# A change to a kernel

A Trainium2 kernel in raw Bass. Each change is traced through the code before it is run; then its result is given, and at the end why.

## The inputs

From the reference program:

~~~python
kernel_name = 'mk_xattn_ffn_d1_seqx_r4_b34ea5'
~~~

The reference program's inputs, by name, type and shape:

~~~text
x: float32 [8, 256, 256]
ctx_1024: float32 [8, 77, 256]
L0_xattn_ln_gamma: float32 [256]
L0_xattn_ln_beta: float32 [256]
L0_xattn_w_q: float32 [256, 1024]
L0_xattn_w_kv: float32 [256, 2048]
L0_xattn_w_out: float32 [1024, 256]
L0_xattn_b_out: float32 [256]
L0_xattn_gate: float32 [1]
L0_ffn_w_gate: int32 [768, 256]
L0_ffn_w_up: int32 [768, 256]
L0_ffn_w_down: int32 [256, 768]
~~~

## The kernel

This version passes the check below. Parts that the changes do not touch are left out, as marked.

~~~python
from contextlib import ExitStack
import concourse.bass as bass
from concourse import mybir
F32 = mybir.dt.float32
F32R = mybir.dt.float32r
I32 = mybir.dt.int32
ACT = mybir.ActivationFunctionType
ALU = mybir.AluOpType
AXIS_X = mybir.AxisListType.X
P = 128
BANK = 512
HEADS = 16
EPS = 1e-5
RSQRT_SEED = 0x5F3759DF
# ... lines 15 to 26 stand in the diff
POOL_START = "XS F0 F1 F2 Ta X Tb P0 P1".split()
ACT_TS = "1 3 5 6 8 10 12 13 15".split()
STATS_AFTER = "k2 w0 w1 k3 k4 w2 t2 t3".split()
# ... lines 30 to 36 stand in the diff
                     w_gate, w_up, w_down, out):
    B, S, D = x.shape
    K = ctx_in.shape[1]
    INNER = w_q.shape[1]
    DH = INNER // HEADS
    HID = w_gate.shape[0]
    DC = D // P
    NT = S // P
    IC = INNER // P
    FC = HID // P
# ... lines 47 to 49 left out
    CR = B * K
    RC = (CR + P - 1) // P
    HALF = B // 2
    HC = HALF * K
# ... lines 54 to 56 left out
    BK = HB * K
    Q = NT * P
# ... lines 59 to 61 left out
    LN_STEPS = 2 + 9
# ... lines 63 to 68 left out
    whole, weights_in, parts_in, before_loop = ExitStack(), ExitStack(), ExitStack(), ExitStack()
    with whole:
        def sem(name):
            return whole.enter_context(nc.semaphore(name))
        def sb(name, shape, dt=F32, where=whole):
            return where.enter_context(nc.sbuf_tensor(name, shape, dt))
# ... lines 75 to 78 left out
        ident = sb("ident", [P, P])
# ... lines 80 to 102 left out
        wg = sb("wg", [P, DC, HID], F32R)
        wu = sb("wu", [P, DC, HID], F32R)
        wd = sb("wd", [P, FC, D], F32R)
# ... lines 106 to 140 left out
        h_hi = sb("h_hi", [P, FC, Q], F32R)
        h_lo = sb("h_lo", [P, FC, Q], F32R)
        x1_hat = sb("x1_hat", [P, NT, D])
        x2_hi = sb("x2_hi", [P, DC, Q], F32R)
        x2_lo = sb("x2_lo", [P, DC, Q], F32R)
# ... lines 146 to 148 left out
        stream = sb("stream", [P, 2, NT, D])
        tanh_g = sb("tanh_g", [P, 2, Q])
        hid = sb("hid", [P, 2, Q])
        stats = sb("stats", [P, NT, 6])
        mv = sb("mv", [P, NT, 2])
        var_eps = sb("var_eps", [P, NT])
        rstd = sb("rstd", [P, NT])
        tmp = sb("tmp", [P, NT])
        spare = sb("spare", [P, 1])
        ps = whole.enter_context(nc.psum_tensor("ps", [P, 8, BANK], F32))
        ps_p = ps[:, 4:6, :]
        s_in = {n: sem(f"in_{n}") for n in "wq wv wo wg wu wd small".split()}
# ... lines 161 to 170 left out
        s_float = [sem(f"{n}_made_float") for n in ("wg", "wu", "wd")]
        s_large = [sem(f"largest_of_{n}") for n in ("wg", "wu", "wd")]
        s_row, s_rows = sem("largest_of_a_partition"), sem("largest_of_partitions_transposed")
        s_flag = sem("inexact_flag_step")
        s_wf = [sem(f"{n}_in_place") for n in ("wg", "wu", "wd")]
        s_tgate, s_bias = sem("tanh_gate_ready"), sem("bias_ready")
        s_stat, s_aggr, s_ln = sem("x_stats_done"), sem("x_aggr_done"), sem("x_norm_step")
        xln_in, xres_in, v_in, y_out = sem("xln_in"), sem("xres_in"), sem("v_in"), sem("y_out")
        scores_done, pt_done, pv_done = sem("scores_done"), sem("pt_done"), sem("pv_done")
        xt_done, x2t_done, gu_done = sem("xt_done"), sem("x2t_done"), sem("gu_done")
        down_done, proj_done = sem("down_done"), sem("proj_done")
        max_done, sub_done, sum_done, rec_done = sem("max_done"), sem("sub_done"), sem("sum_done"), sem("rec_done")
        olo_done, x2lo_done, gated, hid_done = sem("olo_done"), sem("x2lo_done"), sem("gated"), sem("hid_done")
        x1_done, stat_done, ln_step, x1hat_done = sem("x1_done"), sem("stat_done"), sem("ln_step"), sem("x1hat_done")
        aggr_done, spare_cleared = sem("aggr_done"), sem("spare_cleared")
        consts_set = sem("consts_set")
        xhat_done, y_done = sem("xhat_done"), sem("y_done")
        exp_done, pt_copied, ohi_done = sem("exp_done"), sem("pt_copied"), sem("ohi_done")
        thi_done, tanh_done, hhi_done = sem("thi_done"), sem("tanh_done"), sem("hhi_done")
        x2hi_done, xn_done, xnhi_done = sem("x2hi_done"), sem("xn_done"), sem("xnhi_done")
        probs_done, tlo_done, hlo_done = sem("probs_done"), sem("tlo_done"), sem("hlo_done")
        xres_biased, xnlo_done = sem("xres_biased"), sem("xnlo_done")
        shared = [n for n in PE_ORDER if n in ("X1T", "XT", "G0", "G1", "G2", "G3", "G4", "G5", "D0", "D1", "O0", "O1")]
        bank = {n: MISC_BANKS[i % len(MISC_BANKS)] for i, n in enumerate(shared)}
        def last_user(b, name):
            at = shared.index(name) - len(MISC_BANKS)
# ... lines 197 to 230 left out
        def banks_of(n):
# ... lines 232 to 234 left out
            if j[0] == "k":
                at = 2 * ((j[1] + 1) % 3)
# ... lines 237 to 239 left out
            if j[0] == "t":
                at = 2 * ((n - first_t) % 4)
                return [at, at + 1]
            if j[0] == "v":
                at = V_BANKS[n - first_v]
                return [other if at is None else at]
            return [bank[{m: n for n, m in stand_in.items()}[n]]]
        def job_of(token):
            if token[0] == "v":
                return first_v + int(token[1:])
        act_t = {first_t + i for i in range(4 * IC) if str(i % 16) in ACT_TS}
        both = [n for n in range(first_t)]
        act_jobs = both + sorted(act_t) + [job_of(s) for s in ACT_START if job_of(s) is not None]
        dve_jobs = both + [n for n in range(first_t, first_v) if n not in act_t]
        dve_jobs += [job_of(s) for s in DVE_START if job_of(s) is not None]
        dve_jobs += [copied_at[s] for s in DVE_ORDER if s in copied_at]
        by_act = {n: i + 1 for i, n in enumerate(act_jobs)}
        by_dve = {n: i + 1 for i, n in enumerate(dve_jobs)}
        holder, before = {}, []
        for n in range(len(jobs)):
            before.append(sorted({holder[k] for k in banks_of(n) if k in holder}))
            holder.update({k: n for k in banks_of(n)})
        def evacuated(eng, n):
            if n in by_act:
                eng.wait_ge(s_act, by_act[n])
            if n in by_dve:
                eng.wait_ge(s_dve, by_dve[n])
        turn_parity = [0]
        def residual_of(b, ago=0):
            return stream[:, (turn_parity[0] + ago) % 2]
        def x_room(b):
            return x_ln[:] if b == 0 else x_rooms[:, (b - 1) % 4 * NT:((b - 1) % 4 + 1) * NT, :]
        def score_bank(b, u, r):
            return SCORE_BANKS[(2 * NU * b + 2 * u + r) % len(SCORE_BANKS)]
        def last(b):
            return isinstance(b, int) and b == B
        def hid_of(b, f):
            return t_all[:, 0, f, 0:Q] if last(b) else hid[:, f % 2, :]
        def tanh_of(b, f):
# ... lines 279 to 284 stand in the diff
            j, b = jobs[n], banks_of(n)[0]
            if j[0] == "ctx":
                return ps[:, b, 0:DC * P].rearrange("p (c r) -> p c r", c=DC)[:, :, 0:rows(j[1])]
            if j[0] == "v":
                return ps[0:rows(j[1]), b, :]
            if j[0] == "k":
                return ps[:, b:b + 2, 0:HC]
            if j[0] == "t":
                return ps[:, b:b + 2, 0:HC].rearrange("p e (b k) -> p e b k", k=K)
            return ps[:, b, :].rearrange("p (c r) -> p c r", c=2)
        def v_slot(r):
            return r if r < VS else VS - 2
        def target(n):
# ... lines 298 to 300 left out
            if j[0] == "wg":
# ... lines 302 to 318 left out
        def rsqrt(step, r, v, half, tmp):
            tt = nc.gpsimd.tensor_tensor
            n = v.shape[1]
            step(tt(half, v, consts[:, 1, 0:n], ALU.mult))
            step(nc.gpsimd.tensor_scalar(r.bitcast(I32), v.bitcast(I32), -0.5, RSQRT_SEED, ALU.mult, ALU.add))
            for _ in range(3):
                step(tt(tmp, r, r, ALU.mult))
                step(tt(tmp, tmp, half, ALU.mult))
                step(tt(tmp, tmp, consts[:, 2, 0:n], ALU.add))
                step(tt(r, tmp, r, ALU.mult))
        def start(order, stages):
            for name in order:
                part, fn, *args = stages.get(name, (None, None))
                if part == "start":
                    fn(*args)
                elif part == "next":
# ... lines 335 to 344 stand in the diff
                    fn(b, *args)
                if part == "ffn" and ffn:
                    fn(b, *args)
                if part == "ffn" and not ffn and "fill" in stages:
                    stages["fill"](name)
                if part == "next" and nxt:
# ... lines 351 to 361 stand in the diff
            def weights_in_place(i):
                if i == 1:
                    sp.wait_ge(s_wol, 1)
                if i == 2:
                    sp.wait_ge(s_ln, 2 * X_STEPS)
                for f in range(FC // 2):
                    evacuated(sp, first_f + i * FC // 2 + f)
                sp.dma_start((wg, wu, wd)[i][:].bitcast(F32), (wg_t, wu_t, wd_t)[i][:]).then_inc(s_wf[i], 16)
            def load_res(b):
# ... lines 371 to 376 left out
                sp.dma_start(residual_of(b), x_dram[:, b]).then_inc(xres_in, 16)
# ... lines 378 to 381 left out
            def store(b):
                if last(b):
                    for t in range(NT):
                        sp.wait_ge(y_done, NT * (b - 1) + t + 1)
                        sp.dma_start(out_dram[:, b - 1, t], residual_of(b, 1)[:, t]).then_inc(y_out, 16)
                    return
                sp.wait_ge(y_done, NT * b)
                sp.dma_start(out_dram[:, b - 1], residual_of(b, 1)).then_inc(y_out, 16)
# ... lines 390 to 415 left out
            for name, raw, w in (("wg", wg_raw, w_gate), ("wu", wu_raw, w_up), ("wd", wd_raw, w_down)):
                sp.dma_start(raw[:].bitcast(I32), w.rearrange("(r p) n -> p r n", p=P)).then_inc(s_in[name], 16)
# ... lines 418 to 423 left out
            sp.dma_start(bias[:], b_out.rearrange("(a n) -> a n", a=1).to_broadcast([P, D])).then_inc(s_in["small"], 16)
            for b in range(5, B):
# ... lines 426 to 433 left out
                sp.dma_start(v_scratch[r * P:r * P + rows(r), :],
                             v_out[0:rows(r), v_slot(r), :]).then_inc(s_vrow[r], 16)
                if r == 1:
                    sp.wait_ge(s_vrow[0], 16)
                    load_v(0)
            stages = {"RES": ("now", load_res), "LN": ("next", lambda n: load_ln(n + 1)),
# ... lines 440 to 445 stand in the diff
            mm = nc.tensor.matmul
            def job(n):
                j = jobs[n]
                kind = j[0]
                for m in before[n]:
                    evacuated(pe, m)
                if n >= first_f:
                    claim(0, {m: s for s, m in stand_in.items()}[n])
                    pe.wait_ge(xn_done, DC)
                o = psum_of(n)
                if kind == "ctx":
# ... lines 457 to 459 left out
                    for c in range(DC):
                        ins = nc.tensor.transpose(o[:, c, :], ctx_raw[0:m, j[1], c * P:(c + 1) * P], ident[0:m, 0:m])
                if kind == "k":
# ... lines 463 to 466 left out
                    for n2 in range(2):
# ... lines 468 to 470 left out
                        for c in range(DC):
                            mm(o[:, n2, :], wk_hi[:, c, ws], ct_hi[:, c, cols], start=c == 0, stop=False)
                            mm(o[:, n2, :], wk_hi[:, c, ws], ct_lo[:, c, cols], start=False, stop=False)
                            ins = mm(o[:, n2, :], wk_lo[:, c, ws], ct_hi[:, c, cols], start=False, stop=c == DC - 1)
                if kind == "wq":
                    if j[1] == 0:
                        pe.wait_ge(s_in["wq"], 16)
                    for a in range(2):
                        i = 2 * j[1] + a
                        for c in range(DC):
                            ins = nc.tensor.transpose(o[:, a, c * P:(c + 1) * P],
                                                      wq_raw[:, c, i * P:(i + 1) * P], ident[:])
                if kind == "t":
# ... lines 484 to 490 left out
                    for at, (w, k) in enumerate(terms):
                        for e in range(2):
                            ds = slice(e * DH, (e + 1) * DH)
                            ins = mm(ps[:, banks_of(n)[e], 0:HC], w[ds, i, ws], k[ds, i, cols],
                                     start=at == 0, stop=at == len(terms) - 1)
                if kind == "v":
# ... lines 497 to 500 left out
                    for c in range(DC):
                        mm(o, ct_hi[:, c, rs], wv_hi[:, c, cols], start=c == 0, stop=False)
                        mm(o, ct_hi[:, c, rs], wv_lo[:, c, cols], start=False, stop=False)
                        ins = mm(o, ct_lo[:, c, rs], wv_hi[:, c, cols], start=False, stop=c == DC - 1)
                if kind in ("wg", "wu", "wd"):
# ... lines 506 to 510 left out
                    for a in range(2):
                        for c in range(2):
                            if kind == "wd":
                                f = 2 * j[1] + a
                                ins = nc.tensor.transpose(o[:, a, c * P:(c + 1) * P],
                                                          wd_raw[:, c, f * P:(f + 1) * P], ident[:])
                            else:
                                raw = wg_raw if kind == "wg" else wu_raw
                                ins = nc.tensor.transpose(o[:, c, a * P:(a + 1) * P],
                                                          raw[:, 2 * j[1] + a, c * P:(c + 1) * P], ident[:])
                ins.then_inc(s_job, 1)
            def warm_up(at, times):
                for _ in range(times):
                    mm(ps[:, at, 0:P], ident[:], ident[:], start=True, stop=True)
            def transpose_largest():
                pe.wait_ge(s_row, 1)
                pe.wait_ge(xn_done, DC)
                nc.tensor.transpose(ps[0:1, bank["XT"], 0:P], largest_row[:], ident[:]).then_inc(s_rows, 1)
# ... lines 529 to 534 left out
            def claim(b, name):
                if isinstance(b, int) and b < 0:
                    return
                user = last_user(b, name)
                if user:
                    pe.wait_ge(*user)
            def scores(b, u):
# ... lines 542 to 551 left out
                for r in range(2):
# ... lines 553 to 563 left out
                    for c in range(DC):
                        ins = mm(o, xn_lo[:, c, qs], t_hi[:, c, cols], start=False, stop=c == DC - 1)
                    ins.then_inc(scores_done, 1)
            def transpose_probs(b, g, t):
# ... lines 568 to 572 left out
                for q in range(2):
# ... lines 574 to 578 left out
                    for h in range(HB):
                        hh = q * HB + h
                        ins = nc.tensor.transpose(ps_p[0:K, m % 2, h * P:(h + 1) * P],
                                                  probs[:, u, hh * K:(hh + 1) * K], ident[:])
                    ins.then_inc(pt_done, 1)
            def values(b, g):
# ... lines 585 to 587 left out
                for i in range(2):
                    for pair in range(2):
                        for e in range(2):
                            h = 4 * i + 2 * pair + e
                            gh = g * HG + h
                            ins = mm(ps_p[e * DH:(e + 1) * DH, i, pair * Q:(pair + 1) * Q],
                                     v[:, gh * DH:(gh + 1) * DH], pt[:, h, :], start=True, stop=True)
                    ins.then_inc(pv_done, 1)
            def transpose_x(n):
                pe.wait_ge(xhat_done, NT * (n + 1))
                if isinstance(n, int) and n == 0:
                    evacuated(pe, last_t)
                if isinstance(n, int) and n == 1:
                    pe.wait_ge(s_flag, 1)
                claim(n - 1, "XT")
                for c in range(DC):
                    for t in range(NT):
                        ins = nc.tensor.transpose(ps[:, bank["XT"], c * Q + t * P:c * Q + (t + 1) * P],
# ... lines 606 to 621 stand in the diff
                if f == 0:
# ... lines 623 to 630 stand in the diff
                    for x2 in (x2_hi, x2_lo):
                        if f == 0 and at == 0 and x2 is x2_lo:
                            pe.wait_ge(x2lo_done, b)
                        for c in range(DC):
# ... lines 635 to 655 stand in the diff
                o = ps[:, bank[f"D{t}"], 0:D]
                ts = slice(t * P, (t + 1) * P)
                for f in range(FC):
                    if t == 0:
                        pe.wait_ge(hhi_done, FC * (b - 1) + f + 1)
                    mm(o, whole(h_hi[:, f, ts], general), whole(wd[:, f, :], general), start=f == 0, stop=False)
                    if t == 0:
                        pe.wait_ge(hlo_done, FC * (b - 1) + f + 1)
                    ins = mm(o, whole(h_lo[:, f, ts], general), whole(wd[:, f, :], general), start=False, stop=f == FC - 1)
                ins.then_inc(down_done, 1)
            def project(b, t):
                if isinstance(b, int) and b == 0 and t == 0:
                    pe.wait_ge(s_wol, 1)
                claim(b, f"O{t}")
                o = ps[:, bank[f"O{t}"], 0:D]
                ts = slice(t * P, (t + 1) * P)
                for i in range(IC):
                    if t == 0 and i % 2 == 0:
                        pe.wait_ge(ohi_done, NU * b + i // 2 + 1)
                    mm(o, o_hi[:, i, ts], wo_hi[:, i, :], start=i == 0, stop=False)
                    mm(o, o_hi[:, i, ts], wo_lo[:, i, :], start=False, stop=False)
                    if t == 0 and i % 2 == 0:
                        pe.wait_ge(olo_done, NU * b + i // 2 + 1)
                    ins = mm(o, o_lo[:, i, ts], wo_hi[:, i, :], start=False, stop=i == IC - 1)
                ins.then_inc(proj_done, 1)
            def stages_of(general):
                stages = {"X1T": ("ffn", transpose_x1), "XT": ("next", transpose_x)}
                for u in range(NU):
                    stages[f"S{u}"] = ("next" if u < HOISTED else "now", scores, u)
                    stages[f"T{u}"] = ("now", transpose_probs, u // NT, u % NT)
                for t in range(NT):
                    stages[f"V{t}"] = ("now", values, t)
                    stages[f"D{t}"] = ("ffn", down, t, general)
                    stages[f"O{t}"] = ("now", project, t)
# ... lines 690 to 695 stand in the diff
            pe.wait_ge(s_flag, 2)
# ... lines 697 to 706 stand in the diff
                act.wait_ge(s_job, n + 1)
                if n < first_t:
                    for part in parts(n):
                        ins = nc.scalar.copy(part[1], part[0])
                    ins.then_inc(s_act, 1)
                else:
                    if jobs[n][0] == "v" and jobs[n][1] == VS:
                        act.wait_ge(s_vrow[v_slot(VS)], 16)
                    nc.scalar.copy(target(n), psum_of(n)).then_inc(s_act, 1)
            def wk_part(i):
                cols = slice(WK_AT[i] * P, WK_AT[i + 1] * P)
                act.wait_ge(s_wk[WK_AT[i] * WP // IC], 16)
                nc.scalar.copy(wk_hi[:, :, cols], wk_raw[:, :, cols]).then_inc(s_wkh, 1)
            def wout_hi():
                act.wait_ge(s_in["wo"], 16)
                act.wait_ge(s_job, last_v + 1)
                nc.scalar.copy(wo_hi[:], wo_raw[:]).then_inc(s_woh, 1)
# ... lines 724 to 732 left out
            def tanh_of_gate():
                act.wait_ge(s_in["small"], 64)
                nc.scalar.activation(tgate[:], tgate[:], ACT.Tanh).then_inc(s_tgate, 1)
            def exponentials(b, u):
                act.wait_ge(sub_done, 2 * (NU * b + u + 1))
                nc.scalar.activation(probs[:, u, :], probs[:, u, :], ACT.Exp, scale=SCALE).then_inc(exp_done, 1)
# ... lines 739 to 762 left out
            def split_t(n, g):
# ... lines 764 to 770 left out
                nc.scalar.copy(t_hi[:, :, g * GK:(g + 1) * GK],
                               t_all[:, :, n, g * GK:(g + 1) * GK]).then_inc(thi_done, 1)
            def affine_x(n):
# ... lines 774 to 779 left out
                for c in range(DC):
                    nc.scalar.activation(xn[:, c, :], ps[:, bank["XT"], c * Q:(c + 1) * Q], ACT.Identity,
                                         scale=gamma[:, c:c + 1], bias=beta[:, c:c + 1]).then_inc(xn_done, 1)
                act.wait_ge(xn_done, DC * (n + 1))
                if not (isinstance(n, int) and n == 0):
                    act.wait_ge(scores_done, 2 * NU * n)
                nc.scalar.copy(xn_hi[:], xn[:]).then_inc(xnhi_done, 1)
# ... lines 787 to 795 stand in the diff
            def split_h(b, f):
                act.wait_ge(hid_done, FC * (b - 1) + f + 1)
                nc.scalar.copy(h_hi[:, f, :], hid_of(b, f)).then_inc(hhi_done, 1)
            stages = {"X1": ("ffn", split_x2), "X": ("next", affine_x),
                      "Ta": ("next", split_t, 0), "Tb": ("next", split_t, 1)}
            for u in range(NU):
                stages[f"E{u}"] = ("next" if u < HOISTED else "now", exponentials, u)
                stages[f"C{u}"] = ("now", copy_pt, u // NT, u % NT)
            for g in range(2):
                stages[f"O{g}"] = ("now", copy_o, g)
# ... lines 806 to 815 stand in the diff
            pool.wait_ge(s_ident0, 1)
            nc.gpsimd.affine_select(out=ident[:], in_=ident[:], compare_op=ALU.not_equal, fill=1.0,
                                    base=0, pattern=[[-1, P]], channel_multiplier=1).then_inc(s_ident, 1)
            for i, value in enumerate((EPS, -0.5, 1.5)):
                nc.gpsimd.memset(consts[:, i, :], value).then_inc(consts_set, 1)
            for i in range(len(WK_AT) - 1):
                cols = slice(WK_AT[i] * P, WK_AT[i + 1] * P)
                pool.wait_ge(s_wkh, i + 1)
                nc.gpsimd.tensor_tensor(wk_lo[:, :, cols], wk_raw[:, :, cols], wk_hi[:, :, cols].bitcast(F32),
                                        ALU.subtract).then_inc(s_wkl, 1)
# ... lines 826 to 828 left out
            nc.gpsimd.tensor_tensor(wv_lo, wv_raw[:], wv_hi.bitcast(F32), ALU.subtract).then_inc(s_wvl, 1)
            steps = [0]
            def step(ins):
                steps[0] += 1
                ins.then_inc(s_ln, 1)
                if steps[0] % X_STEPS > 0:
                    pool.wait_ge(s_ln, steps[0])
            def x_scales(first, end):
                pool.wait_ge(consts_set, 3)
                pool.wait_ge(s_aggr, NT * end)
                at = slice(NT * first, NT * end)
# ... lines 840 to 843 left out
            def to_float(i):
                name, raw = (("wg", wg_raw), ("wu", wu_raw), ("wd", wd_raw))[i]
                pool.wait_ge(s_in[name], 16)
                nc.gpsimd.tensor_copy(raw[:], raw[:].bitcast(I32)).then_inc(s_float[i], 1)
            def wout_lo():
                pool.wait_ge(s_woh, 1)
                nc.gpsimd.tensor_tensor(wo_lo[:], wo_raw[:], wo_hi[:].bitcast(F32), ALU.subtract).then_inc(s_wol, 1)
            def normalise(b, u):
                pool.wait_ge(rec_done, NU * b + u + 1)
                p = probs[:, u, :].rearrange("p (h k) -> p h k", k=K)
                nc.gpsimd.tensor_tensor(p, p, total[:, u, :].unsqueeze(2).to_broadcast([P, HG, K]),
                                        ALU.mult).then_inc(probs_done, 1)
            def split_t(n, g):
                pool.wait_ge(thi_done, 2 * n + g + 1)
                cols = slice(g * GK, (g + 1) * GK)
                nc.gpsimd.tensor_tensor(t_lo[:, :, cols], t_all[:, :, n, cols], t_hi[:, :, cols].bitcast(F32),
                                        ALU.subtract).then_inc(tlo_done, 1)
            def split_xn(n):
                pool.wait_ge(xnhi_done, n + 1)
                nc.gpsimd.tensor_tensor(xn_lo[:], xn[:], xn_hi[:].bitcast(F32), ALU.subtract).then_inc(xnlo_done, 1)
            def split_h(b, f):
# ... lines 865 to 870 stand in the diff
                pool.wait_ge(xres_in, 16 * (b + 1))
                nc.gpsimd.tensor_tensor(residual_of(b), residual_of(b), bias[:].unsqueeze(1).to_broadcast([P, NT, D]),
                                        ALU.add).then_inc(xres_biased, 1)
            stages = {"Ta": ("next", split_t, 0), "Tb": ("next", split_t, 1), "B": ("now", bias_x),
                      "X": ("next", split_xn)}
            for u in range(NU):
# ... lines 877 to 889 stand in the diff
                dve.wait_ge(s_job, n + 1)
                if n < first_t:
                    dve.wait_ge(s_act, by_act[n])
                    for psum, hi, lo in parts(n):
                        ins = nc.vector.tensor_tensor(lo, psum, hi.bitcast(F32), ALU.subtract)
                    ins.then_inc(s_dve, 1)
                else:
                    nc.vector.tensor_copy(target(n), psum_of(n)).then_inc(s_dve, 1)
            def stat(i):
# ... lines 899 to 907 left out
                nc.vector.bn_aggr(mv1[:, i, :], stats1[:, i % 2, :]).then_inc(s_aggr, 1)
# ... lines 909 to 911 left out
            def gated_bias():
                dve.wait_ge(s_tgate, 1)
                nc.vector.tensor_scalar(bias[:], bias[:], tgate[:, 0:1], None, ALU.mult).then_inc(s_bias, 1)
# ... lines 915 to 923 left out
            def exactness():
                dve.wait_ge(s_rows, 1)
                nc.vector.reduce_max(largest_of_all[:], ps[0:1, bank["XT"], 0:P], AXIS_X).then_inc(s_flag, 1)
# ... lines 927 to 934 left out
            def maxima(b, u):
                half = 2 * (NU * b + u)
                psum = [ps[:, score_bank(b, u, r), 0:BK].rearrange("p (h k) -> p h k", k=K) for r in range(2)]
                heads = [slice(r * HB, (r + 1) * HB) for r in range(2)]
                for r in range(2):
# ... lines 940 to 942 left out
                    nc.vector.reduce_max(top[:, u, heads[r]], psum[r], AXIS_X).then_inc(max_done, 1)
                if b > 0:
                    dve.wait_ge(pt_done, 8 * (b - 1) + 2 * (u + 1))
                for r in range(2):
                    dve.wait_ge(max_done, half + r + 1)
                    nc.vector.tensor_tensor(
                        probs[:, u, r * BK:(r + 1) * BK].rearrange("p (h k) -> p h k", k=K), psum[r],
                        top[:, u, heads[r]].unsqueeze(2).to_broadcast([P, HB, K]),
                        ALU.subtract).then_inc(sub_done, 1)
# ... lines 952 to 959 left out
            def split_o(b, g):
                for i in range(2):
# ... lines 962 to 965 left out
                    nc.vector.tensor_tensor(o_lo[:, 2 * n:2 * n + 2, :],
                                            ps_p[:, i, :].rearrange("p (i q) -> p i q", i=2),
                                            o_hi[:, 2 * n:2 * n + 2, :].bitcast(F32), ALU.subtract).then_inc(olo_done, 1)
            def split_x2(b):
                dve.wait_ge(x2hi_done, b)
                nc.vector.tensor_tensor(x2_lo[:], ps[:, bank["X1T"], :].rearrange("p (c q) -> p c q", c=DC),
                                        x2_hi[:].bitcast(F32), ALU.subtract).then_inc(x2lo_done, 1)
# ... lines 973 to 979 stand in the diff
                dve.wait_ge(gated, n + 1)
                nc.vector.tensor_tensor(hid_of(b, f), hid_of(b, f), gate_up_psum(b, f)[:, Q:2 * Q],
                                        ALU.mult).then_inc(hid_done, 1)
            def normalise_x(n):
                if n in (0, FIRST_X):
                    dve.wait_ge(s_ln, X_STEPS if n == 0 else 2 * X_STEPS)
                dve.wait_ge(xln_in, 16 * (n + 1))
                if not (isinstance(n, int) and n == 0):
                    dve.wait_ge(xt_done, n)
                for t in range(NT):
                    col = NT * n + t
                    at = slice(col, col + 1) if isinstance(n, int) else bass.ds(col, 1)
                    nc.vector.tensor_scalar(x_hat[:, t, :], x_ln[:, t, :], mean1[:, at], rstd1[:, at],
                                            ALU.subtract, ALU.mult).then_inc(xhat_done, 1)
# ... lines 994 to 1000 stand in the diff
                    dve.wait_ge(xres_biased, b + 1)
                x1 = residual_of(b)[:, t, :]
                nc.vector.scalar_tensor_tensor(x1, ps[:, bank[f"O{t}"], 0:D], tgate[:, 0:1], x1,
                                               ALU.mult, ALU.add).then_inc(x1_done, 1)
# ... lines 1005 to 1010 stand in the diff
                    nc.vector.bn_aggr(mv[:, t, :], stats[:, t, :]).then_inc(aggr_done, 1)
                norm_scale(b)
            def norm_scale(b):
                dve.wait_ge(aggr_done, NT * (b + 1))
                done = [LN_STEPS * b]
                def step(ins):
                    done[0] += 1
                    ins.then_inc(ln_step, 1)
                    if done[0] < LN_STEPS * (b + 1):
                        dve.wait_ge(ln_step, done[0])
                step(nc.vector.tensor_scalar(var_eps[:], mv[:, :, 1], EPS, None, ALU.add))
                step(nc.vector.tensor_scalar(rstd[:].bitcast(I32), var_eps[:].bitcast(I32), -0.5, RSQRT_SEED,
                                             ALU.mult, ALU.add))
                for i in range(3):
                    step(nc.vector.tensor_tensor(tmp[:], rstd[:], rstd[:], ALU.mult))
                    step(nc.vector.scalar_tensor_tensor(tmp[:], tmp[:], -0.5, var_eps[:], ALU.mult, ALU.mult))
                    step(nc.vector.scalar_tensor_tensor(rstd[:], tmp[:], 1.5, rstd[:], ALU.add, ALU.mult))
                assert done[0] == LN_STEPS * (b + 1)
            def normalise_x1(b):
                dve.wait_ge(ln_step, LN_STEPS * (b + 1))
# ... lines 1031 to 1036 stand in the diff
                stages[f"M{u}"] = ("next" if u < HOISTED else "now", maxima, u)
                stages[f"Z{u}"] = ("next" if u < HOISTED else "now", sums, u)
            for t in range(NT):
                stages[f"O{t}"] = ("now", split_o, t)
                stages[f"Y{t}"] = ("ffn", result, t)
# ... lines 1042 to 1047 stand in the diff
            stages["job"] = copy
            for i in range(3):
                stages[f"B{i}"] = ("start", largest_weight, i)
            stages["BC"], stages["BR"] = ("start", largest_of_partition), ("start", exactness)
# ... lines 1052 to 1058 stand in the diff
    import numpy as np
    import concourse.bacc as bacc
    from concourse.bass_utils import run_bass_kernel_spmd
    nc = bacc.Bacc("TRN2", target_bir_lowering=False, num_devices=1)
    arrays, args = {}, []
    for name in _INS:
        a = np.ascontiguousarray(inputs[name])
        arrays[f"in_{name}"] = a
        args.append(nc.dram_tensor(f"in_{name}", a.shape, mybir.dt.from_np(a.dtype), kind="ExternalInput").ap())
    shape = arrays["in_x"].shape
    args.append(nc.dram_tensor("out", shape, F32, kind="ExternalOutput").ap())
    xattn_ffn_kernel(nc, *args)
    r = run_bass_kernel_spmd(nc, [arrays], core_ids=[0])
    return r.results[0]["out"]
~~~

## The check

Each version is built for the chip and then run in the instruction-level simulator with its race detector on. The run must end, and the outputs must be finite and agree with the reference within bounds. A version can fail by a data race, a semaphore race, a deadlock, NaN or inf, wrong values, a read of memory that it has not written, or a refusal by the build. The simulator fills memory that was never written with NaN and refuses most reads of bytes that still belong to an earlier tile.

## Change 1, to the kernel above

~~~diff
--- before.py
+++ after.py
@@ -15,12 +15,19 @@
 HOISTED = 2
 MISC_BANKS = (6, 7, 3)
 SCORE_BANKS = (0, 1, 2)
-LAST_BANKS = (0, 1, 2, 4, 5, 6)
+LAST_BANKS = (1, 2, 4, 5, 0, 7)
+LAST_X1T_BANKS = (0, 6)
+LAST_DOWN_BANKS = (3, 6)
 PE_ORDER = "T0 S2 T1 X1T S3 V0 XT G0 G1 G2 T2 G3 S0 T3 G4 G5 V1 S1 O0 O1 D0 D1".split()
 DVE_ORDER = "LN1 M2 LN Z2 X1 M3 O0 H0 Z3 H1 H2 M0 H3 H4 O1 Z0 H5 M1 R0 Z1 R1 AG Y0 Y1".split()
 ACT_ORDER = "Ta C0 C1 E2 X1 O0 X WO t0 t1 E3 t2 h0 C2 Tb t3 h1 C3 h2 t4 E0 h3 O1 h4 t5 h5 E1".split()
 POOL_ORDER = "P2 Ta X h0 P3 B WO h1 h2 h3 h4 Tb P0 h5 P1 XS2".split()
 SP_ORDER = "RES V LN OUT".split()
+PE_END = "O0.7 O1.7 xa D0.7 ga0 ga1 ga2 ga3 ga4 ga5 xb D1.7 gb0 gb1 gb2 gb3 gb4 gb5 da db".split()
+ACT_END = "xa ta0 ta1 ha0 ta2 ha1 ta3 ha2 ta4 ha3 ta5 xb ha4 tb0 ha5 tb1 hb0 tb2 hb1 tb3 hb2 tb4 hb3 tb5 hb4 hb5".split()
+DVE_END = ("R0.7 na0 na1 na2 na3 na4 na5 na6 na7 na8 na9 na10 na11 la R1.7 xa nb0 nb1 nb2 Y0.7 nb3 nb4 Ha0 nb5 nb6 Ha1 nb7 nb8 Ha2 "
+           "nb9 nb10 nb11 lb Ha3 Ha4 xb Ha5 Hb0 Y1.7 Hb1 Hb2 Hb3 Hb4 Hb5 ya yb").split()
+POOL_END = "ha0 ha1 ha2 ha3 ha4 ha5 hb0 hb1 hb2 hb3 hb4 hb5".split()
 PE_START = "v0 XT v1 v2 v3 S0 v4 FL S1 v5 v6 v7 v8 v9".split()
 ACT_START = "Ta X v0 v1 v2 v3 Tb v4 E0 v5 TG E1 v6 v7 v8 v9".split()
 DVE_START = "LN B0 B1 B2 BC M0 BR s4 M1 Z0 Z1 s5 s6 s7 BI".split()
@@ -30,7 +37,7 @@
 V_BANKS = (4, 5, None, 2, 3, 4, 5, None, 4, 5)
 FIRST_X = 4
 CTX_FIRST = 3
-WARM_UP = (8, 2, 8, 2)
+WARM_UP = (8, 2)
 EXACT = 4096.0
 QUANT = 1.0 / 127.0
 def xattn_ffn_kernel(nc, x, ctx_in, ln_gamma, ln_beta, w_q, w_kv, w_out, b_out, gate,
@@ -279,6 +286,14 @@
             return t_all[:, 1, f, 0:Q] if last(b) else tanh_g[:, f % 2, :]
         def gate_up_psum(b, f):
             return ps[:, LAST_BANKS[f], :] if last(b) else ps[:, bank[f"G{f}"], :]
+        def tile(t):
+            return slice(t * P, (t + 1) * P)
+        def count_in_tile(t, f):
+            return FC * (B - 1) + FC * t + f + 1
+        def down_psum(b, t):
+            return ps[:, LAST_DOWN_BANKS[t] if last(b) else bank[f"D{t}"], 0:D]
+        def x1t_psum(t):
+            return ps[:, LAST_X1T_BANKS[t], 0:DC * P].rearrange("p (c q) -> p c q", c=DC)
         def rows(r):
             return min(P, CR - r * P)
         def psum_of(n):
@@ -335,10 +350,20 @@
                     fn(0, *args)
                 else:
                     stages["job"](job_of(name))
-        def body(order, stages, b, now=True, ffn=True, nxt=True):
+        def finish(order, stages):
+            for token in order:
+                name, _, b = token.partition(".")
+                part, fn, *args = stages[name]
+                if b:
+                    fn(int(b), *args)
+                else:
+                    fn(*args)
+        def body(order, stages, b, now=True, ffn=True, nxt=True, later=()):
             turn_parity[0] = b % 2
             for name in order:
                 part, fn, *args = stages[name]
+                if f"{name}.{b}" in later:
+                    continue
                 if part == "first" and b == 0:
                     fn(*args)
                 if part == "now" and now:
@@ -351,11 +376,10 @@
                     fn(b + 1, *args)
         def first_round(order, stages):
             body(order, stages, 0, ffn=False)
-        def other_rounds(order, stages):
+        def other_rounds(order, stages, later=()):
             for b in range(1, B - 1):
                 body(order, stages, b)
-            body(order, stages, B - 1, nxt=False)
-            body(order, stages, B, now=False, nxt=False)
+            body(order, stages, B - 1, nxt=False, later=later)
         block = whole.enter_context(nc.Block())
         @block.sync
         def _(sp):
@@ -440,6 +464,7 @@
                       "OUT": ("ffn", store), "V": ("next", load_v)}
             first_round(SP_ORDER, stages)
             other_rounds(SP_ORDER, stages)
+            body(SP_ORDER, stages, B, now=False, nxt=False)
             sp.wait_ge(y_out, 16 * (B - 1 + NT))
         @block.tensor
         def _(pe):
@@ -606,16 +631,19 @@
                                                   x_hat[:, t, c * P:(c + 1) * P], ident[:])
                 ins.then_inc(xt_done, 1)
             def transpose_x1(b):
-                if last(b):
-                    warm_up(0, WARM_UP[2])
                 pe.wait_ge(x1hat_done, NT * b)
                 for c in range(DC):
                     for t in range(NT):
                         ins = nc.tensor.transpose(ps[:, bank["X1T"], c * Q + t * P:c * Q + (t + 1) * P],
                                                   x1_hat[:, t, c * P:(c + 1) * P], ident[:])
                 ins.then_inc(x2t_done, 1)
-                if last(b):
-                    warm_up(0, WARM_UP[3])
+            def transpose_x1_tile(t):
+                pe.wait_ge(x1hat_done, NT * (B - 1) + t + 1)
+                if t == 1:
+                    pe.wait_ge(x1_done, NT * B)
+                for c in range(DC):
+                    ins = nc.tensor.transpose(x1t_psum(t)[:, c, :], x1_hat[:, t, c * P:(c + 1) * P], ident[:])
+                ins.then_inc(x2t_done, 1)
             def whole(ap, general):
                 return ap.bitcast(F32) if general else ap
             def gate_up(b, f, general):
@@ -623,8 +651,7 @@
                     pe.wait_ge(s_wf[0], 16)
                     pe.wait_ge(s_wf[1], 16)
                     pe.wait_ge(x2hi_done, b)
-                if not last(b):
-                    claim(b, f"G{f}")
+                claim(b, f"G{f}")
                 fs = slice(f * P, (f + 1) * P)
                 o = gate_up_psum(b, f)
                 for w, at in ((wg, 0), (wu, Q)):
@@ -635,21 +662,34 @@
                             ins = mm(o[:, at:at + Q], whole(w[:, c, fs], general), whole(x2[:, c, :], general),
                                      start=x2 is x2_hi and c == 0, stop=x2 is x2_lo and c == DC - 1)
                 ins.then_inc(gu_done, 1)
-            def last_down(general):
+            def gate_up_tile(t, f, general):
+                if f == 0:
+                    pe.wait_ge(x2hi_done, B + t)
+                if t == 1:
+                    pe.wait_ge(hid_done, count_in_tile(0, f))
+                elif LAST_BANKS[f] == bank["D0"]:
+                    pe.wait_ge(y_done, NT * (B - 2) + 1)
+                fs = slice(f * P, (f + 1) * P)
+                o = gate_up_psum(B, f)
+                for w, at in ((wg, t * P), (wu, Q + t * P)):
+                    for x2 in (x2_hi, x2_lo):
+                        if f == 0 and w is wg and x2 is x2_lo:
+                            pe.wait_ge(x2lo_done, B + t)
+                        for c in range(DC):
+                            ins = mm(o[:, at:at + P], whole(w[:, c, fs], general), whole(x2[:, c, tile(t)], general),
+                                     start=x2 is x2_hi and c == 0, stop=x2 is x2_lo and c == DC - 1)
+                ins.then_inc(gu_done, 1)
+            def down_tile(t, general):
+                if t == 0:
+                    pe.wait_ge(y_done, NT * (B - 1))
+                o = ps[:, LAST_DOWN_BANKS[t], 0:D]
                 for f in range(FC):
-                    pe.wait_ge(hlo_done, FC * (B - 1) + f + 1)
-                    for t in range(NT):
-                        o = ps[:, bank[f"D{t}"], 0:D]
-                        ts = slice(t * P, (t + 1) * P)
-                        mm(o, whole(h_hi[:, f, ts], general), whole(wd[:, f, :], general), start=f == 0, stop=False)
-                        ins = mm(o, whole(h_lo[:, f, ts], general), whole(wd[:, f, :], general), start=False, stop=f == FC - 1)
-                        if f == FC - 1:
-                            ins.then_inc(down_done, 1)
+                    pe.wait_ge(hhi_done, count_in_tile(t, f))
+                    mm(o, whole(h_hi[:, f, tile(t)], general), whole(wd[:, f, :], general), start=f == 0, stop=False)
+                    pe.wait_ge(hlo_done, count_in_tile(t, f))
+                    ins = mm(o, whole(h_lo[:, f, tile(t)], general), whole(wd[:, f, :], general), start=False, stop=f == FC - 1)
+                ins.then_inc(down_done, 1)
             def down(b, t, general):
-                if last(b):
-                    if t == 0:
-                        last_down(general)
-                    return
                 if t == 0:
                     pe.wait_ge(s_wf[2], 16)
                 claim(b, f"D{t}")
@@ -690,6 +730,11 @@
                 for f in range(FC):
                     stages[f"G{f}"] = ("ffn", gate_up, f, general)
                 stages["job"], stages["fill"] = job, lambda name: job(stand_in[name])
+                for t in range(NT):
+                    stages["x" + "ab"[t]] = ("start", transpose_x1_tile, t)
+                    stages["d" + "ab"[t]] = ("start", down_tile, t, general)
+                    for f in range(FC):
+                        stages["g" + "ab"[t] + str(f)] = ("start", gate_up_tile, t, f, general)
                 stages["FL"] = ("start", transpose_largest)
                 return stages
             start(PE_START, stages_of(False))
@@ -697,10 +742,12 @@
             inexact_here = pe.value_load(inexact[0:1, 0:1])
             with pe.If(inexact_here > 0):
                 first_round(PE_ORDER, stages_of(True))
-                other_rounds(PE_ORDER, stages_of(True))
+                other_rounds(PE_ORDER, stages_of(True), PE_END)
+                finish(PE_END, stages_of(True))
             with pe.Else():
                 first_round(PE_ORDER, stages_of(False))
-                other_rounds(PE_ORDER, stages_of(False))
+                other_rounds(PE_ORDER, stages_of(False), PE_END)
+                finish(PE_END, stages_of(False))
         @block.scalar
         def _(act):
             def copy(n):
@@ -787,9 +834,19 @@
             def split_x2(b):
                 act.wait_ge(x2t_done, b)
                 nc.scalar.copy(x2_hi[:], ps[:, bank["X1T"], :].rearrange("p (c q) -> p c q", c=DC)).then_inc(x2hi_done, 1)
+            def split_x2_tile(t):
+                act.wait_ge(x2t_done, B + t)
+                nc.scalar.copy(x2_hi[:, :, tile(t)], x1t_psum(t)).then_inc(x2hi_done, 1)
+            def tanh_tile(t, f):
+                act.wait_ge(gu_done, count_in_tile(t, f))
+                nc.scalar.activation(tanh_of(B, f)[:, tile(t)], gate_up_psum(B, f)[:, tile(t)], ACT.Tanh,
+                                     scale=QUANT / 2).then_inc(tanh_done, 1)
+            def split_h_tile(t, f):
+                act.wait_ge(hid_done, count_in_tile(t, f))
+                nc.scalar.copy(h_hi[:, f, tile(t)], hid_of(B, f)[:, tile(t)]).then_inc(hhi_done, 1)
             def tanh(b, f):
                 act.wait_ge(gu_done, FC * (b - 1) + f + 1)
-                if f >= 2 and not last(b):
+                if f >= 2:
                     act.wait_ge(gated, FC * (b - 1) + f - 1)
                 nc.scalar.activation(tanh_of(b, f), gate_up_psum(b, f)[:, 0:Q], ACT.Tanh,
                                      scale=QUANT / 2).then_inc(tanh_done, 1)
@@ -806,10 +863,16 @@
             for f in range(FC):
                 stages[f"t{f}"] = ("ffn", tanh, f)
                 stages[f"h{f}"] = ("ffn", split_h, f)
+            for t in range(NT):
+                stages["x" + "ab"[t]] = ("start", split_x2_tile, t)
+                for f in range(FC):
+                    stages["t" + "ab"[t] + str(f)] = ("start", tanh_tile, t, f)
+                    stages["h" + "ab"[t] + str(f)] = ("start", split_h_tile, t, f)
             stages["job"], stages["WO"], stages["TG"] = copy, ("first", wout_hi), ("start", tanh_of_gate)
             start(ACT_START, stages)
             first_round(ACT_ORDER, stages)
-            other_rounds(ACT_ORDER, stages)
+            other_rounds(ACT_ORDER, stages, ACT_END)
+            finish(ACT_END, stages)
         @block.gpsimd
         def _(pool):
             nc.gpsimd.memset(ident[:], 0.0).then_inc(s_ident0, 1)
@@ -865,6 +928,10 @@
                 pool.wait_ge(hhi_done, FC * (b - 1) + f + 1)
                 nc.gpsimd.tensor_tensor(h_lo[:, f, :], hid_of(b, f), h_hi[:, f, :].bitcast(F32),
                                         ALU.subtract).then_inc(hlo_done, 1)
+            def split_h_tile(t, f):
+                pool.wait_ge(hhi_done, count_in_tile(t, f))
+                nc.gpsimd.tensor_tensor(h_lo[:, f, tile(t)], hid_of(B, f)[:, tile(t)], h_hi[:, f, tile(t)].bitcast(F32),
+                                        ALU.subtract).then_inc(hlo_done, 1)
             def bias_x(b):
                 if isinstance(b, int) and b == 0:
                     pool.wait_ge(s_bias, 1)
@@ -877,13 +944,16 @@
                 stages[f"P{u}"] = ("next" if u < HOISTED else "now", normalise, u)
             for f in range(FC):
                 stages[f"h{f}"] = ("ffn", split_h, f)
+                for t in range(NT):
+                    stages["h" + "ab"[t] + str(f)] = ("start", split_h_tile, t, f)
             stages["XS"], stages["XS2"] = ("start", x_scales, 0, FIRST_X), ("first", x_scales, FIRST_X, B)
             stages["WO"] = ("first", wout_lo)
             for i in range(3):
                 stages[f"F{i}"] = ("start", to_float, i)
             start(POOL_START, stages)
             first_round(POOL_ORDER, stages)
-            other_rounds(POOL_ORDER, stages)
+            other_rounds(POOL_ORDER, stages, POOL_END)
+            finish(POOL_END, stages)
         @block.vector
         def _(dve):
             def copy(n):
@@ -973,7 +1043,7 @@
             def hidden(b, f):
                 n = FC * (b - 1) + f
                 dve.wait_ge(tanh_done, n + 1)
-                if f >= 2 and not last(b):
+                if f >= 2:
                     dve.wait_ge(hlo_done, n - 1)
                 nc.vector.scalar_tensor_tensor(hid_of(b, f), tanh_of(b, f), 1.0,
                                                gate_up_psum(b, f)[:, 0:Q], ALU.add, ALU.mult).then_inc(gated, 1)
@@ -994,7 +1064,7 @@
             def result(b, t):
                 dve.wait_ge(down_done, NT * (b - 1) + t + 1)
                 x1 = residual_of(b, 1)[:, t, :]
-                nc.vector.scalar_tensor_tensor(x1, ps[:, bank[f"D{t}"], 0:D], 0.5 * QUANT ** 3, x1, ALU.mult, ALU.add).then_inc(y_done, 1)
+                nc.vector.scalar_tensor_tensor(x1, down_psum(b, t), 0.5 * QUANT ** 3, x1, ALU.mult, ALU.add).then_inc(y_done, 1)
             def residual(b, t):
                 dve.wait_ge(proj_done, NT * b + t + 1)
                 if t == 0:
@@ -1005,6 +1075,8 @@
                 dve.wait_ge(x1_done, NT * b + t + 1)
                 nc.vector.bn_stats(stats[:, t, :], x1).then_inc(stat_done, 1)
             def aggregate(b):
+                if b == B - 1:
+                    return
                 dve.wait_ge(stat_done, NT * (b + 1))
                 nc.vector.memset(spare[:], 0.0).then_inc(spare_cleared, 1)
                 for t in range(NT):
@@ -1031,6 +1103,45 @@
                 for t in range(NT):
                     nc.vector.tensor_scalar(x1_hat[:, t, :], residual_of(b, 1)[:, t, :], mv[:, t, 0:1], rstd[:, t:t + 1],
                                             ALU.subtract, ALU.mult).then_inc(x1hat_done, 1)
+            def scale_step_tile(t, i):
+                col = slice(t, t + 1)
+                done = LN_STEPS * (B - 1 + t)
+                if i == 0:
+                    dve.wait_ge(stat_done, NT * (B - 1) + t + 1)
+                    nc.vector.bn_aggr(mv[:, t, :], stats[:, t, :]).then_inc(aggr_done, 1)
+                    return
+                if i == 1:
+                    dve.wait_ge(aggr_done, NT * (B - 1) + t + 1)
+                    nc.vector.tensor_scalar(var_eps[:, col], mv[:, col, 1], EPS, None, ALU.add).then_inc(ln_step, 1)
+                    return
+                dve.wait_ge(ln_step, done + i - 1)
+                if i == 2:
+                    nc.vector.tensor_scalar(rstd[:, col].bitcast(I32), var_eps[:, col].bitcast(I32), -0.5, RSQRT_SEED,
+                                            ALU.mult, ALU.add).then_inc(ln_step, 1)
+                elif i % 3 == 0:
+                    nc.vector.tensor_tensor(tmp[:, col], rstd[:, col], rstd[:, col], ALU.mult).then_inc(ln_step, 1)
+                elif i % 3 == 1:
+                    nc.vector.scalar_tensor_tensor(tmp[:, col], tmp[:, col], -0.5, var_eps[:, col], ALU.mult,
+                                                   ALU.mult).then_inc(ln_step, 1)
+                else:
+                    nc.vector.scalar_tensor_tensor(rstd[:, col], tmp[:, col], 1.5, rstd[:, col], ALU.add,
+                                                   ALU.mult).then_inc(ln_step, 1)
+            def normalise_x1_tile(t):
+                dve.wait_ge(ln_step, LN_STEPS * (B + t))
+                nc.vector.tensor_scalar(x1_hat[:, t, :], residual_of(B, 1)[:, t, :], mv[:, t, 0:1], rstd[:, t:t + 1],
+                                        ALU.subtract, ALU.mult).then_inc(x1hat_done, 1)
+            def split_x2_tile(t):
+                dve.wait_ge(x2hi_done, B + t)
+                nc.vector.tensor_tensor(x2_lo[:, :, tile(t)], x1t_psum(t), x2_hi[:, :, tile(t)].bitcast(F32),
+                                        ALU.subtract).then_inc(x2lo_done, 1)
+            def hidden_tile(t, f):
+                n = count_in_tile(t, f)
+                h, psum = hid_of(B, f)[:, tile(t)], gate_up_psum(B, f)
+                dve.wait_ge(tanh_done, n)
+                nc.vector.scalar_tensor_tensor(h, tanh_of(B, f)[:, tile(t)], 1.0, psum[:, tile(t)], ALU.add,
+                                               ALU.mult).then_inc(gated, 1)
+                dve.wait_ge(gated, n)
+                nc.vector.tensor_tensor(h, h, psum[:, Q + t * P:Q + (t + 1) * P], ALU.mult).then_inc(hid_done, 1)
             stages = {"X1": ("ffn", split_x2), "LN": ("next", normalise_x), "AG": ("now", aggregate),
                       "LN1": ("ffn", lambda b: normalise_x1(b - 1))}
             for u in range(NU):
@@ -1042,6 +1153,15 @@
                 stages[f"R{t}"] = ("now", residual, t)
             for f in range(FC):
                 stages[f"H{f}"] = ("ffn", hidden, f)
+            for t in range(NT):
+                name = "ab"[t]
+                stages["l" + name] = ("start", normalise_x1_tile, t)
+                stages["x" + name] = ("start", split_x2_tile, t)
+                stages["y" + name] = ("start", result, B, t)
+                for i in range(LN_STEPS + 1):
+                    stages[f"n{name}{i}"] = ("start", scale_step_tile, t, i)
+                for f in range(FC):
+                    stages[f"H{name}{f}"] = ("start", hidden_tile, t, f)
             for b in range(FIRST_X, B):
                 stages[f"s{b}"] = ("start", stats_of, b)
             stages["BI"] = ("start", gated_bias)
@@ -1052,7 +1172,8 @@
             stages["fill"] = lambda name: copy(copied_at[name]) if name in copied_at else None
             start(DVE_START, stages)
             first_round(DVE_ORDER, stages)
-            other_rounds(DVE_ORDER, stages)
+            other_rounds(DVE_ORDER, stages, DVE_END)
+            finish(DVE_END, stages)
 _INS = ["x", "ctx_1024", "L0_xattn_ln_gamma", "L0_xattn_ln_beta", "L0_xattn_w_q", "L0_xattn_w_kv",
         "L0_xattn_w_out", "L0_xattn_b_out", "L0_xattn_gate", "L0_ffn_w_gate", "L0_ffn_w_up", "L0_ffn_w_down"]
 def kernel(**inputs):
~~~

### Trace

1. The hunks, in order.
- Constants: `LAST_BANKS` becomes (1, 2, 4, 5, 0, 7). `LAST_X1T_BANKS`, `LAST_DOWN_BANKS` and four `*_END` orders are new, and `WARM_UP` is shorter.
- Helpers: `tile`, `count_in_tile`, `down_psum`, `x1t_psum`.
- `finish` is new, `body` gains `later`, and `other_rounds` drops `body(..., B, ...)`. These touch `turn_parity`.
- SP keeps the round-B body explicitly.
- PE: `transpose_x1_tile`, `gate_up_tile`, `down_tile`; `last_down` goes.
- ACT: `split_x2_tile`, `tanh_tile`, `split_h_tile`.
- Pool: `split_h_tile`, writing `h_lo`.
- DVE: `result` uses `down_psum`, `aggregate` skips round B-1, and there are per-tile scale steps, normalise, split and hidden.

2. Sizes. `s4` to `s7` cover `range(FIRST_X, B)`, so B = 8. G0 to G5 give FC = 6. The two `rearrange` halves and tile names a and b give NT = 2, so Q = 256. `".7"` is therefore round B-1, and `f"{name}.{b}" in later` skips exactly O0, O1, D0, D1, R0, R1, Y0 and Y1 in round 7. Each returns in an END order, and no skipped token is lost.

3. Banks. `shared` in `PE_ORDER` order is X1T XT G0 G1 G2 G3 G4 G5 O0 O1 D0 D1, over (6, 7, 3). That gives X1T 6, G3 3, G4 6, G5 7, O0 3, O1 6, D0 7, D1 3.

4. Does `xa` overwrite bank 0 while scores are still being read? It waits `x1hat_done` 15. That follows `la`, after R0.7, after `proj_done`, after the `olo_done` waits that cover the whole attention of round 7. The score readers lie before that chain. `xb` writes bank 6, last read as O1 by R1.7, and waits `x1_done` 16. Closed.

5. The `ga` banks. ga0 and ga1 use 1 and 2 (scores), ga2 and ga3 use 4 and 5 (`ps_p`). All had their readers finished by the projection. ga4 uses bank 0, where X1T of tile 0 lay; ga0 already waited `x2lo_done` 8, which is the DVE's last read of it, and the ACT read preceded that. ga5 uses 7 = D0's bank and waits `y_done` 2*6+1 = 13, Y0.7's increment. The `gb` jobs wait `hid_done` 43+f, which comes after both the tanh and gating reads of tile a. Each `start` clears bits over the bank, but the tile a groups are complete by then and their values have been consumed. Closed.

6. `da` writes bank 3 after `y_done` 14 (Y1.7 read D1 there). `db` writes bank 6 after gb0 waited `x2lo_done` 9. Closed.

7. Counters. `x1hat_done` is 14 after round 7's LN1, then 15 and 16. `x2t_done`, `x2hi_done` and `x2lo_done` are 7, then 8 and 9. `gu_done` to `hlo_done` are 42, then `count_in_tile` runs 43 to 54. `ln_step`: 11 per round gives 77 after rounds 0 to 6. Tile a takes 78 to 88 and tile b 89 to 99, against waits 11*(8+t) = 88 and 99. `aggr_done` goes 14, then 15 and 16. `aggregate(7)` returns, so nothing is counted twice. Closed.

8. Deadlock on the orders? PE: O0, O1, xa, D0, ga. DVE: R0, na, la, R1, xa, nb, Y0, Ha0. R1 needs O1, issued before xa on PE. Y0 needs D0, issued before ga0. ga5 waits Y0, which precedes Ha0. ACT's order puts xb after ta5. DVE reaches its xb after lb and Ha4, and Ha5 after it. PE's xb follows ga5 and waits `x1hat_done` 16 from lb. Y1 comes after Hb0: Hb0 needs tb0, from gb0, which PE issues after D1.7. ACT's tb1 and onward need gb1, which waits Ha1. Nothing cycles.

9. Which half of `stream` do the finish tokens address? `residual_of(b, ago=0)` returns `stream[:, (turn_parity[0] + ago) % 2]`; its `b` is unused. Only `body` sets `turn_parity[0] = b % 2`. Formerly `body(..., B, ...)` set 8 % 2 = 0, so `residual_of(b, 1)` gave half 1. `finish` calls `fn(int(b), *args)` or `fn(*args)` and sets nothing. On the DVE the last `body` is round 7, which leaves parity 1.

10. With parity 1: R0.7 uses `residual_of(7)`, half 1, right. Y0.7 uses `residual_of(7, 1)`, half 0, round 6's data, right. `la` and `lb` use `residual_of(B, 1)`, half (1+1)%2 = 0, yet their rows are x1 of round 7, held in half 1. `ya` and `yb` are `result(B, t)`, also half 0. So the final normalise reads round 6's residual with round 7's statistics, and the final result is added into half 0. SP still runs `body(SP_ORDER, stages, B, ...)`, parity 0, so `store(8)` sends half 1: x1 without its feed-forward. Wrong values are certain for the last batch on every schedule, unless something stops the run earlier.

11. Does the misplaced write also collide? `store(7)`, traced in SP's round 7 with parity 1, waits `y_done` 14 and issues `sp.dma_start(out_dram[:, b - 1], residual_of(b, 1)).then_inc(y_out, 16)`, a DMA read of half 0. `ya` writes half 0. Its wait is `down_done` 15, whose chain runs through PE, ACT, Pool and DVE. The printed chain back from `down_done`, through `hlo_done`, `hhi_done` and `hid_done`, never waits on `y_out`; the printed wait on it is SP's own at the end. The DMA page of the Trainium skill says that the ordering an author has for a DMA is its completion semaphore, and nothing on the DVE side observes it here. Y1.7 orders the start of the store, but nothing orders its end before `ya`. The read of half 0 by the store and the writes by `ya` and `yb` are unordered.

12. Remaining places. The operand shapes match: `x1t_psum(t)` is [128, 2, 128] against `x2_hi[:, :, tile(t)]`, and Pool reads SBUF only. `hid_of(B, f)` and `tanh_of(B, f)` lie in `t_all`, whose round 7 users ended before the projection. No further fault appears.

13. Ranking. Both faults have one cause, the parity left at 1 in `finish`. The wrong last batch shows only when outputs are compared. The unordered pair, `store(7)`'s DMA read against `ya`'s write of `stream` half 0, is met during the run by a detector that asks whether any semaphore orders two accesses. If the detector judged only actual overlap in time, the store could have ended by then and wrong values would be the report. The forecast is a data race, with wrong values next.

Verdict before the run: it fails with a data race (chance of passing: 3 in 100).

### Result

The version failed with a data race.

~~~text
RaceCondition: Single-core race (core 0)
WRITE(stream) without proper synchronization with prior op READ(stream) that updates y_out to 112, but this WRITE only waited on y_out >= 96. The prior op is SDMA packets on HWDGE queue of SP (qSPDynamicHW) engines 0,1,2,3,4,5,6,7,8,9,10,11,12,13,14,15 (#62 on engine 0).
Prior Instruction I-174 :  SP DMACopy wait:S[y_done]>=14 out=[dt.float32@out_set+393216:[[256, 128], [32768, 2], [1, 256]]] in=[dt.float32@stream_set:[[1024, 128], [256, 2], [1, 256]]] queue=qSPDynamicHW mode=Copy oob_is_err=True cce_op=AluOpType.bypass single_packet=False ant_dge_precooked=True  update:S[y_out]+=16
Current Instruction I-8053 : DVE TensorScalarPtr wait:S[down_done]>=15 out=[dt.float32@stream_set:[[1024, 128], [1, 256]]] in=[dt.float32@ps_set+1536:[[4096, 128], [1, 256]], 0.00000024409497637892914, dt.float32@stream_set:[[1024, 128], [1, 256]]] op0=AluOpType.mult reverse0=False op1=AluOpType.add reverse1=False apply_transpose=False is_tensor_scalar_addr=False is_scalar_tensor_tensor=True is_tensor_tensor_scan=False negate_second_output=False  update:S[y_done]++1
~~~

## Trying a fix

Steps 9 to 11 found this: I-174 is `store(7)` reading `stream` half 0 and raising `y_out` to 112; I-8053 is `ya`, whose write had only `y_out >= 96` behind it. `finish` must set each token's own parity: 7 for `.7` tokens, B otherwise.

~~~diff
--- before.py
+++ after.py
@@ -354,4 +354,5 @@
             for token in order:
                 name, _, b = token.partition(".")
+                turn_parity[0] = int(b or B) % 2
                 part, fn, *args = stages[name]
                 if b:
~~~

Tokens marked `.7` keep parity 1, so `R0.7` uses half 1 and `Y0.7` half 0. The unmarked tokens get parity 0, so `la`, `lb`, `ya` and `yb` address half 1, which holds round 7's rows and which `store(8)` sends after `y_done` 15 and 16. The store of half 0 no longer meets a write. No semaphore or count changes. The remaining risk is a wrong value or a race in `yb` or the last stores, which the stop at `ya` hid; it weighs little. Chance of passing: 94 in 100.

The patched version passed the check.

In the pass the check found no second fault behind `ya`: `yb`, the last stores and the compared values all hold there; the patched version was not run on a chip. The patch cures the fault. It adds no wait and gives up no overlap and no part of the change. `residual_of` could instead index by its own `b`; `normalise_x1` would then have to pass `residual_of(b)`, since it is called with `b - 1`.

## Why change 1 failed

A buffer half chosen by trace-time state is right only while that state has the parity of the round that the caller means. Before the change, `turn_parity[0] = b % 2` in `body` ran for round B too, so the final result went to the half that `store(7)` does not read. No semaphore between that store and the final result was needed then; the DMA page of the Trainium skill gives the completion semaphore as the order to use where bytes are shared.

A chip would be harmed: by the code, the failing version's `la` normalises round 6's data and `ya` adds into the wrong half, so the last batch is wrong whatever the timing (not run).

The trace in hindsight. The forecast was right, by the right cause; steps 9 to 11 decided it. Step 11's "never waits on `y_out`" was limited to the printed chain; the message shows that a bound on `y_out` does reach the write, one store short, likely through the left-out lines of `load_res`. The result settles step 13's doubt: the report came as a race, before any comparison of values. The wrong last batch follows from the code; no run compared the failing version's values. Steps 4, 5 and 12 rested partly on left-out lines about score, `ps_p` and `t_all` readers, and the patched version passes with those accesses unchanged.

To carry over. When a change moves calls out of the loop driver that sets hidden state, here `turn_parity` in `body`, recompute what each moved helper returns; a function that ignores its own argument, as `residual_of(b, ago)` did, is a place to look.
